# A change to a kernel

A Trainium2 kernel in raw Bass. Each change is traced through the code before it is run; then its result is given, and at the end why.

## The inputs

From the reference program:

~~~python
kernel_name = 'mk_adaln_ffn_d2_seqx_r8_e472f6'
~~~

The reference program's inputs, by name, type and shape:

~~~text
x: float32 [32, 128, 128]
cond_1024: float32 [32, 128]
L0_cond_gate_w: float32 [384, 4]
L0_cond_gate_b: float32 [4]
L0_cond_time_w: float32 [128, 8]
L0_cond_time_b: float32 [8]
L0_cond_ew1: float32 [4, 128, 512]
L0_cond_eb1: float32 [4, 512]
L0_cond_ew2: float32 [4, 512, 128]
L0_cond_eb2: float32 [4, 128]
L0_cond_sw1: float32 [128, 512]
L0_cond_sb1: float32 [512]
L0_cond_sw2: float32 [512, 128]
L0_cond_sb2: float32 [128]
L0_ffn_w_router: float32 [128, 8]
L0_ffn_w_gating: float32 [128, 8]
L0_ffn_w_gate: float32 [8, 128, 512]
L0_ffn_w_up: float32 [8, 128, 512]
L0_ffn_w_down: float32 [8, 512, 128]
L1_cond_W_router: float32 [8, 256]
L1_cond_router_bias: float32 [8]
L1_cond_s_w1: float32 [2, 256, 128]
L1_cond_s_w3: float32 [2, 256, 128]
L1_cond_s_w2: float32 [2, 128, 256]
L1_cond_r_w1: float32 [8, 128, 128]
L1_cond_r_w2: float32 [8, 128, 128]
L1_ffn_U1: float32 [128, 32]
L1_ffn_V1: float32 [32, 512]
L1_ffn_b1: float32 [512]
L1_ffn_U2: float32 [512, 32]
L1_ffn_V2: float32 [32, 128]
L1_ffn_b2: float32 [128]
~~~

## The kernel

This version passes the check below. Parts that the changes do not touch are left out, as marked.

~~~python
from contextlib import ExitStack
import concourse.bass as bass
from concourse import mybir
ALU = mybir.AluOpType
ACT = mybir.ActivationFunctionType
F32 = mybir.dt.float32
F32R = mybir.dt.float32r
AX = mybir.AxisListType.X
P = 128
NB = 32
NT = NB * P
BLK = 512
NBLK = NT // BLK
SEG = (0, 42, 86, 128)
LATE = NBLK - 3
LAG = 5
NH = LAG + 1
NS = 4
NG = 3
NZ = 4
NO = 2
WARM = 2
SM = {}
_at = 0
for _name, _n in [("gw", 12), ("tw", 8), ("wrx", 8), ("wrt", 8), ("rw", 16), ("gb", 4), ("tb", 8), ("rb", 8),
                  ("sb1", 4), ("sb2", 1), ("b1", 4), ("b2", 1), ("cond", 32), ("desc8", 8),
                  ("group", 13), ("m2", 1), ("slot", 68), ("upto", 160), ("tri32", 32), ("sample", 128),
                  ("ident", 128), ("ones", 128)]:
    SM[_name] = (_at, _at + _n)
    _at += _n
SMALL = _at
SOON = SM["m2"][1]
AW = 1024
BW = 1536
UP = 2048
DN = 1536
FW = 1184
BIG = 3e38
FULL, HALVES = 13, 8
NGRP = FULL + HALVES
NPAIR = 4 * FULL + 2 * HALVES
def group_order():
    full = [(4 * i, 4, i) for i in range(FULL)]
    half = [(4 * FULL + 2 * i, 2, FULL + i) for i in range(HALVES)]
    return [(full if c == "F" else half).pop(0) for c in "HFFFHFHFFHFHFFHFFHFFH"]
GROUPS = group_order()
FRONT = 6
UROW = 1024 + 4
DROW = 1024 + 1 + P
NR = 3
LOW = slice(64, 96)
class Item:
    def __init__(self, kind, blk, ex, f, last):
        self.kind, self.blk, self.ex, self.f, self.last = kind, blk, ex, f, last
        self.cols = GROUPS[blk][1] * P if kind == "G" else BLK
        self.inplace = kind in "AG" or (kind == "F" and blk >= LATE and f % 2 == 1)
class Order:
    def __init__(self, sem):
        self.sem, self.at = sem, {}
    def add(self, key):
        self.at[key] = len(self.at) + 1
    def of(self, key):
        return self.sem, self.at[key]
def plan():
    items = []
    for blk in range(FRONT):
        items += [Item("A", blk, 0, f, f == 3) for f in range(4)]
    for g in range(NGRP):
        items += [Item("G", g, 0, f, f == 3) for f in range(4)]
    for blk in range(FRONT, NBLK):
        items += [Item("A", blk, 0, f, f == 3) for f in range(4)]
    for ex in range(8):
        for blk in range(NBLK):
            items += [Item("B", blk, ex, f, f == 3) for f in range(4)]
    def shared(blk):
        return [Item("S", blk, f // 2, f % 2, False) for f in range(4)]
    def routed(blk):
        return [Item("R", blk, e, 0, e == 7) for e in range(8)]
    def final(blk):
        return [Item("F", blk, 0, f, f == 3) for f in range(4)]
    for b in range(0, NBLK, 2):
        items += shared(b) + shared(b + 1)
        for f in (b - 2, b - 1):
            if 0 <= f < LATE:
                items += final(f)
        items += routed(b) + routed(b + 1)
    for b in range(LATE, NBLK):
        items += final(b)
    return items
def bc(ap, axis, shape):
    return ap.unsqueeze(axis).to_broadcast(shape)
def build(nc, x_d, small_d, pack_d, wa_d, wb_d, wc_d, wf_d, scr_d, wup_d, wdown_d, out_d):
    with ExitStack() as ctx:
        def sb(name, shape, dt=F32, c=None):
            return (c or ctx).enter_context(nc.sbuf_tensor(name, shape, dt))
        def sem(name):
            return ctx.enter_context(nc.semaphore(name))
        XT = sb("XT", [P, NBLK, BLK])
        XHL = sb("XHL", [P, NBLK, 2, BLK], F32R)
        XH, XL = XHL[:, :, 0, :], XHL[:, :, 1, :]
        XSAMPLE = XT[:, :, :].rearrange("p b n -> p (b n)").rearrange("p (s t) -> p s t", t=P)
# ... lines 102 to 104 left out
        ST = sb("ST", [P, 2, BW])
        CWB = sb("CWB", [P, 2, 4 * BLK])
        HH = sb("HH", [P, NH, BLK], F32R)
        HL = sb("HL", [P, NH, BLK], F32R)
        TMP = sb("TMP", [P, 2, BLK])
        CB = sb("CB", [P, 2, BLK])
        LR = sb("LR", [P, NB, 16])
        TP = sb("TP", [P, NB, 8])
        Gs = sb("Gs", [P, 3, NB])
        Wseg = sb("Wseg", [P, 3, 4])
        WR = sb("WR", [P, 2, 8], F32R)
        RZ = sb("RZ", [P, 2, 224], F32R)
        small4 = sb("small4", [P, 16, 4])
        pairs = sb("pairs", [P, 2, 4, NPAIR])
        WP = sb("WP", [P, NPAIR])
# ... lines 120 to 130 left out
        GX = sb("GX", [P, NR, BLK], F32, actx)
        GHL = sb("GHL", [P, 2, 2, BLK], F32R, actx)
        AC = sb("AC", [P, NB + 4, P], F32, actx)
        WAS = sb("WAS", [P, 2, 2, 512], F32R, actx)
        GWU = sb("GWU", [P, NR, UROW], F32R, actx)
        GWD = sb("GWD", [P, NR, DROW], F32R, actx)
        WM = sb("WM", [P, 2, BLK], F32, actx)
        actx.close()
        Hf = sb("Hf", [P, NS, BLK])
        FOLD = sb("FOLD", [P, 12, 32])
        WBH1 = sb("WBH1", [P, BW], F32R)
        WBL1 = sb("WBL1", [P, BW], F32R)
        WCH = sb("WCH", [P, UP], F32R)
        WCL = sb("WCL", [P, UP], F32R)
        V2S = sb("V2S", [P, P], F32R)
        V1S = sb("V1S", [P, BLK], F32R)
        Sg = sb("Sg", [P, NG, BLK])
        WD = sb("WD", [P, 12, 4, 32], F32R)
        U2S = sb("U2S", [P, 4, 4, 32], F32R)
        PH = sb("PH", [P, BLK], F32R)
        PS = sb("PS", [P, 2, BLK], F32R)
        QS = sb("QS", [P, BLK], F32R)
        ps = [ctx.enter_context(nc.psum_tensor(f"ps{i}", [P, BLK], F32)) for i in range(8)]
        WBH, WBL = [WBH0, WBH1], [WBL0, WBL1]
        zb, ob, ab = ps[0:NZ], ps[NZ:NZ + NO], ps[NZ + NO:8]
        def S(name):
            return sm[:, SM[name][0]:SM[name][1]]
        def col(name, i=0):
            a = SM[name][0] + i
            return sm[:, a:a + 1]
        f_x = [sem(f"f_x{i}") for i in range(NBLK)]
        f_sm, f_sm2, f_pack = sem("f_sm"), sem("f_sm2"), sem("f_pack")
        f_st = [sem("f_st0"), sem("f_st1")]
        f_wa = [sem(f"f_wa{i}") for i in range(5)]
        f_scr = [[sem(f"f_scr{i}{g}") for g in range(2)] for i in range(2)]
        f_cw = [sem("f_cw0"), sem("f_cw1")]
        f_first = [sem(f"f_first{i}") for i in range(4)]
        f_wex = [sem(f"f_wex{i}") for i in range(4)]
        f_gx, f_gu, f_gd = [[sem(f"{n}{i}") for i in range(NR)] for n in ("f_gx", "f_gu", "f_gd")]
        f_gate = [sem(f"f_gate{i}") for i in range(8)]
        f_out = [sem(f"f_out{i}") for i in range(NBLK)]
        s_zero = sem("s_zero")
        s_warm = sem("s_warm")
        s_z = sem("s_z")
        s_down = sem("s_down")
        s_small = sem("s_small")
        s_act = sem("s_act")
        s_prod = sem("s_prod")
        s_gated = sem("s_gated")
        s_hi_act, s_hi_dve = sem("s_hi_act"), sem("s_hi_dve")
        s_lo_dve, s_lo_pool = sem("s_lo_dve"), sem("s_lo_pool")
        s_wa_hi, s_wa_lo, s_wa0_lo = sem("s_wa_hi"), sem("s_wa_lo"), sem("s_wa0_lo")
        s_w_hi, s_w_lo, s_u2 = sem("s_w_hi"), sem("s_w_lo"), sem("s_u2")
        s_fold, s_wd = sem("s_fold"), sem("s_wd")
        s_x_hi, s_x_lo0, s_x_lo, s_x_end = sem("s_x_hi"), sem("s_x_lo0"), sem("s_x_lo"), sem("s_x_end")
        s_a_hi, s_a_lo = sem("s_a_hi"), sem("s_a_lo")
# ... lines 187 to 195 left out
        items = plan()
        slots = len(items) + LAG + 20
        for k, it in enumerate(items):
# ... lines 199 to 201 left out
        for n, it in enumerate(real):
# ... lines 203 to 205 left out
        for it in real:
# ... lines 207 to 209 left out
        def done(kind, blk, ex, f):
            return pos[kind, blk, ex, f].d
        t_g = done("G", NGRP - 1, 0, 3)
        t_a = [max(t_g, done("A", b, 0, 3)) for b in range(NBLK)]
        t_b = [done("B", b, 7, 3) for b in range(NBLK)]
        t_c = [done("R", b, 7, 0) for b in range(NBLK)]
        t_f = [done("F", b, 0, 3) for b in range(NBLK)]
        def when(times, after=0):
            return {t + after: b for b, t in enumerate(times)}
# ... lines 219 to 250 left out
        split_x = {0: (2, 3), 7: (4,), 17: (5,)}
        g_in, g_best, g_top, g_exp, g_sort, g_count, g_key, g_past, g_table = 9, 10, 11, 12, 13, 13, 14, 15, 18
        g_index, g_sum, g_gate, g_both, g_gates, g_weight = 18, 20, 21, 22, 24, 25
        split_end = {pos["G", g, 0, 2].k: s for g, s in ((2, (6, 0)), (3, (6, 1)), (7, (7, 0)), (8, (7, 1)))}
        split_g = {pos["G", g - 1, 0, 0].k if g else pos["G", 0, 0, 0].k - 1: g for g in range(NGRP)}
        first_b = [pos["B", 0, ex, 0].k for ex in range(8)]
        text = first_b[2]
        fill_b = {pos["G", 8, 0, 0].k: 0, first_b[0] + LAG + 10: 1}
        fill_b |= {first_b[ex - 1] + 2: ex for ex in range(2, 8)}
        split_wb = {t + 7 + k: (ex, k) for t, ex in fill_b.items() if ex for k in range(3)}
        split_wb |= {pos["G", g, 0, 2].k: (0, k) for k, g in enumerate((12, 13, 15))}
        c0 = first_b[1] + LAG + 12
        fill_c = {c0: 0, c0 + 1: 1, c0 + 4: 2, c0 + 6: 3}
        split_wc = {c0 + 2: (0, 0), c0 + 3: (0, 512), c0 + 4: (1, 0), c0 + 5: (1, 512)}
        split_v1, stack_u2, split_v2 = c0 + 9, c0 + 10, c0 + 11
        fold, folded = c0 + 13, c0 + 14
        read = {}
        for it in real:
            if it.last and it.kind in "AGB":
                late = 3 if (it.kind, it.blk, it.ex) == ("B", 0, 0) else 0
                read.setdefault(it.d + late, []).append(it)
        z_users = []
        for k in range(slots):
            if k < len(items) and items[k]:
                it = items[k]
                it.z = []
                for j in range(2 if it.kind in "BS" else 1):
                    it.z.append(len(z_users))
                    z_users.append((it, j))
        n_prod, n_gated = {}, {}
        hi, lo = {}, {}
        n_hi_act = n_hi_dve = n_lo_dve = n_lo_pool = 0
        for it in real:
            if it.kind in "BS":
                n_prod[it.n] = len(n_prod) + 1
            if it.kind == "R":
                n_gated[it.n] = len(n_gated) + 1
            it.hi_act = it.kind in "BS" or (it.kind in "AG" and it.k % (8 if it.k < 16 else 4) != 0) or (
                it.kind == "F" and (it.f == 1 if it.blk >= LATE else it.k % 2 == 1)) or (it.kind == "R" and it.ex % 4 != 3)
            it.lo_pool = (it.kind == "B" and it.k % 4 == 1) or (
                it.kind == "F" and (not it.inplace if it.blk >= LATE else it.k % 2 == 1)) or (
                it.kind == "R" and it.ex % 4 != 1) or (it.kind == "S" and it.blk // 2 == 1)
            if it.hi_act:
                n_hi_act += 1
                hi[it.n] = s_hi_act, n_hi_act
            else:
                n_hi_dve += 1
                hi[it.n] = s_hi_dve, n_hi_dve
            if it.lo_pool:
                n_lo_pool += 1
                lo[it.n] = s_lo_pool, n_lo_pool
            else:
                n_lo_dve += 1
                lo[it.n] = s_lo_dve, n_lo_dve
        def hidden(it):
            if it.kind in "AGF":
                return s_act, it.n + 1
            return (s_gated, n_gated[it.n]) if it.kind == "R" else (s_prod, n_prod[it.n])
        def hidden_place(it):
            return zb[it.z[0] % NZ][:, 0:it.cols] if it.inplace else Hf[:, it.n % NS, :]
        def z_free(z):
            it, j = z_users[z]
            if it.kind == "R":
                return s_gated, n_gated[it.n]
            if it.inplace:
                return lo[it.n]
            return (s_act, it.n + 1) if j == 0 else (s_prod, n_prod[it.n])
        def sg_free(it):
            n = it.n - NG
            while n >= 0:
                if real[n].kind in "BS":
                    return hidden(real[n])
                n -= NG
            return None
        units = {}
        for it in real:
            if it.kind != "F":
                key = (it.kind, it.blk, it.ex) if it.kind in "AGB" else ("C", it.blk)
                it.new = key not in units
                it.u = units.setdefault(key, len(units))
            else:
                it.new = it.f == 0
        n_units_ab = NBLK + NGRP + 8 * NBLK
        def o_free(u):
            return (s_fin, u + 1) if u < n_units_ab else (s_ps, u - n_units_ab + 1)
        t_of = {}
        for it in real:
            if it.kind in "GB" and it.last:
                t_of[it.kind, it.blk, it.ex] = len(t_of)
        def acc_done(t):
            return s_acc, sum(GROUPS[g][1] for g in range(min(t + 1, NGRP))) + max(0, t + 1 - NGRP)
        def acc_a(b):
            return acc_done(NGRP - 1) if b < FRONT else (s_fin, pos["A", b, 0, 3].u + 1)
# ... lines 344 to 348 left out
        for k in range(slots):
# ... lines 350 to 409 left out
            if LAG <= k < len(items) + LAG and items[k - LAG] and items[k - LAG].kind == "F":
                if items[k - LAG].new and items[k - LAG].blk < NBLK - 1:
                    ab_of["Q", items[k - LAG].blk] = len(ab_of)
            if k in split_wb:
# ... lines 414 to 422 left out
        ab_user = {i: key for key, i in ab_of.items()}
        def ab_bank(key):
            return ab[ab_of[key] % 2]
        def ab_free(key):
            user = ab_user[ab_of[key] - 2]
            if user == "gl":
                user = "t"
            if user == "pick":
                user = "B", "turn", 1
            if user[1:2] == ("four",):
                return s_four, 1 if user[0] == "A" else 2
            if user[1:2] == ("logits",):
                user = user[0], 7
            if user[:2] == ("A", "half"):
                user = "A", 4 * user[2] + 3
            return ab_done.of(user)
        def q_bank(b):
            if b == NBLK - 1:
                return ob[(pos["R", b, 7, 0].u + 1) % NO]
            return ab_bank(("Q", b))
        def pick_place(g):
            v = lambda a: a.rearrange("p (t e) -> p t e", e=8)
            if g:
                return [v(ab_bank("pick")[:, i * 128:i * 128 + 128]) for i in range(3)]
            return v(q2[:, 0:128]), v(q2[:, 128:256]), v(q3[:, 128:256])
        def ph_free(key):
            before = [k for k, v in ph.at.items() if v == ph.at[key] - 1]
            if not before:
                return None
            return (s_ps, before[0][1] + 1) if before[0][0] == "P" else ab_done.of(before[0])
        st_fills = [[], []]
        for k in sorted([*fill_b, *fill_c]):
            if k in fill_b:
                st_fills[fill_b[k] % 2].append(("B", fill_b[k]))
            else:
                st_fills[fill_c[k] % 2].append(("C", fill_c[k]))
        st_count = {key: i + 1 for fills in st_fills for i, key in enumerate(fills)}
        for key in st_fills[1]:
            st_count[key] += 1
        def st_split(key):
            if key[0] == "B":
                return w_lo.of(("B", key[1], 2))
            return [w_lo.of(("C", 0, 512)), w_lo.of(("C", 1, 512)), small.of("fold"), w_hi.of("v2")][key[1]]
        last_a = pos["A", NBLK - 1, 0, 3].n + 1
        load_x = {pos["G", g - NR, 0, 1].k: g for g in range(NR, NGRP)}
        load_u = {pos["G", g - NR, 0, 3].k + 1: g for g in range(NR, NGRP)}
        load_d = {pos["G", g - NR, 0, 3].k + LAG + 1: g for g in range(NR, NGRP)}
        gate_slots = {}
        for b in range(NBLK):
            for ex in range(8):
                free = pos["R", b - 1, ex, 0].k if b else done("B", 4 * (ex // 4) + 3, 7, 3)
                gate_slots.setdefault(max(scr_slots["B", b // 4], free) + 1, []).append((b, ex))
        def gate_place(ex):
            return CWB[:, ex // 4, (ex % 4) * BLK:(ex % 4) * BLK + BLK]
        stage_a = [ST[:, 0, 0:AW], ST[:, 1, 0:AW], CWB[:, 0, 0:AW], CWB[:, 0, AW:2 * AW], CWB[:, 1, 0:AW]]
        def tokens(it, part):
            return GHL[:, it.blk % 2, part, 0:it.cols] if it.kind == "G" else XHL[:, it.blk, part, :]
        def tokens_loaded(g):
            return f_gx[g % NR], 16 * sum(GROUPS[i][1] for i in range(g % NR, g + 1, NR))
        def up_weights(it, j):
            if it.kind in "AG":
                a = it.f * P
                wh, wl = expert_weights(0 if it.kind == "A" else it.blk % NR + 1, 0)
                return wh[:, a:a + P], wl[:, a:a + P]
            if it.kind == "B":
                a = j * 512 + it.f * P
                return WBH[it.ex % 2][:, a:a + P], WBL[it.ex % 2][:, a:a + P]
            a = it.ex * 512 + j * 256 + it.f * P if it.kind == "S" else 1024 + it.ex * P
            return WCH[:, a:a + P], WCL[:, a:a + P]
        def down_weights(it):
            if it.kind in "AG":
                a = it.f * P
                wh, wl = expert_weights(0 if it.kind == "A" else it.blk % NR + 1, 1)
                return wh[:, a:a + P], wl[:, a:a + P]
            a = 1024 + it.f * P
            return WBH[it.ex % 2][:, a:a + P], WBL[it.ex % 2][:, a:a + P]
        def expert_weights(i, h):
            if i == 0:
                return WAS[:, h, 0, :], WAS[:, h, 1, :]
            w = (GWD if h else GWU)[:, (i - 1) % NR, :]
            return w[:, 0:512], w[:, 512:1024]
        def biases(g):
            return GWU[:, g % NR, 1024:UROW].bitcast(F32)
        def result_bias(g):
            return GWD[:, g % NR, 1024:1025].bitcast(F32)
        def result_mask(g):
            return GWD[:, g % NR, 1025:DROW].bitcast(F32)
        def block_sums(b):
            return AC[:, 4 * b:4 * b + 4, :].rearrange("p s t -> p (s t)")
        def low_weights(it):
            i = 2 * it.ex + it.f if it.kind == "S" else 4 + it.ex
            return (WD[:, i, :, :] if it.kind in "SR" else U2S[:, it.f, :, :]).rearrange("p r c -> p (r c)")
        def sync_program(e):
            e.dma_start(XT[:, 0, :], x_d[:, 0:BLK]).then_inc(f_x[0], 16)
            e.dma_start(stage_a[0][:, 0:512], wa_d[:, 0:512]).then_inc(f_wa[0], 16)
            e.dma_start(sm[:, 0:SOON], small_d[:, 0:SOON]).then_inc(f_sm, 16)
            e.dma_start(stage_a[0][:, 512:AW], wa_d[:, 512:AW]).then_inc(f_wa[1], 16)
            for b in range(1, NBLK):
                e.dma_start(XT[:, b, :], x_d[:, b * BLK:(b + 1) * BLK]).then_inc(f_x[b], 16)
            e.dma_start(stage_a[1], wa_d[:, AW:2 * AW]).then_inc(f_st[1], 16)
            for i in range(2, 5):
# ... lines 524 to 528 left out
            for k in range(slots):
# ... lines 530 to 586 left out
                if k in fill_b:
                    ex = fill_b[k]
                    slot = ex % 2
                    if ex > 1:
                        i = st_fills[slot].index(("B", ex))
                        e.wait_ge(*st_split(st_fills[slot][i - 1]))
                        if st_fills[slot][i - 1] == ("C", 3):
                            e.wait_ge(*small.of("fold"))
                            e.wait_ge(s_u2, 4)
                    elif ex == 1:
                        e.wait_ge(s_wa_lo, 3)
                    else:
                        e.wait_ge(s_wa_lo, 1)
                        e.wait_ge(s_wa0_lo, 1)
                    e.dma_start(ST[:, slot, :], wb_d[ex]).then_inc(f_st[slot], 16)
                if k in turned_b:
                    g = turned_b[k]
                    e.wait_ge(*ab_done.of(("B", "turn", g)))
                    e.dma_start(scr_d[1, g], q3[:, 0:P]).then_inc(f_scr[1][g], 16)
                if k in fill_c:
                    i = fill_c[k]
                    slot = i % 2
                    j = st_fills[slot].index(("C", i))
                    e.wait_ge(*st_split(st_fills[slot][j - 1]))
                    if i < 2:
                        e.dma_start(ST[:, slot, 0:1024], wc_d[:, i * 1024:i * 1024 + 1024]).then_inc(f_st[slot], 16)
                    elif i == 2:
                        e.dma_start(ST[:, slot, 0:DN], wc_d[:, UP:UP + DN]).then_inc(f_st[slot], 16)
                    else:
                        e.dma_start(ST[:, slot, 0:FW], wf_d).then_inc(f_st[slot], 16)
                if k in add_y:
                    b = add_y[k]
                    e.wait_ge(*ab_done.of(("y", b)))
                    e.dma_start(out_d[:, b * BLK:b * BLK + BLK], CB[:, b % 2, :]).then_inc(f_out[b], 16)
                if LAG <= k < len(items) + LAG and items[k - LAG]:
                    it = items[k - LAG]
                    if it.kind == "B" and it.last and it.blk % 4 == 3 and it.ex < 7:
                        g = it.blk // 4
                        e.wait_ge(s_fin, it.u + 1)
                        src = scr_d[0, g].rearrange("(e t) k -> e (t k)", e=8)[it.ex + 1].partition_broadcast(P)
                        e.dma_start(CWB[:, g, :], src).then_inc(f_cw[g], 16)
            for b in range(NBLK):
                e.wait_ge(f_out[b], 16)
        def indices(engine, g, a, b, most):
            _, v = nc.values_load_multi_w_load_instructions(
                index[0:1, GROUPS[g][2], a:b], engines=(engine,), min_val=0, max_val=most,
                skip_runtime_bounds_check_because="the table counts 32 samples and 4 experts and is clamped")
            return v
        def sources(g):
            return indices(mybir.EngineType.SP, g, 0, GROUPS[g][1], NB - 1) + indices(mybir.EngineType.SP, g, 4, 5, 3)
        def load_tokens(e, g, v):
            for j in range(GROUPS[g][1]):
                e.dma_start(GX[:, g % NR, j * P:j * P + P],
                            XSAMPLE[:, bass.ds(v[j], 1), :].rearrange("p s t -> p (s t)")).then_inc(f_gx[g % NR], 16)
        def load_up(e, g, v):
            e.dma_start(GWU[:, g % NR, :].bitcast(F32),
                        wup_d[bass.ds(v[-1], 1)].rearrange("x p n -> (x p) n")).then_inc(f_gu[g % NR], 16)
        def load_down(e, g, v):
            e.dma_start(GWD[:, g % NR, :].bitcast(F32),
                        wdown_d[bass.ds(v[-1], 1)].rearrange("x p n -> (x p) n")).then_inc(f_gd[g % NR], 16)
        def tensor_program(e):
# ... lines 648 to 651 left out
            for k in range(slots):
                if k == g_in:
                    bk = ab_bank("gl")
                    e.wait_ge(s_gp, 1)
                    e.matmul(bk[0:NB, 4:12], sc[:, :], S("tw"), start=True, stop=True)
# ... lines 657 to 685 left out
                if k == text + 2:
                    e.wait_ge(*ab_free("text"))
                    e.wait_ge(s_gp, 2)
                    e.matmul(ab_bank("text")[:, 0:256], S("ones"), q0[:, 0:256], start=True, stop=True).then_inc(
                        s_small, 1)
                if k in route_a:
# ... lines 692 to 700 left out
                if k in turn_a:
                    g = turn_a[k]
                    e.wait_ge(*ab_free(("A", "turn", g)))
                    e.wait_ge(s_q4, 1 + g)
                    e.transpose(ab_bank(("A", "turn", g))[:, 0:P], q4[:, :], S("ident")).then_inc(s_small, 1)
                if k in route_b:
                    b = route_b[k]
# ... lines 708 to 717 left out
                if k in four:
# ... lines 719 to 721 left out
                    e.wait_ge(s_rz, 3 if layer == "A" else 5)
                    e.wait_ge(s_a_hi if layer == "A" else s_b_hi, NBLK)
                    e.wait_ge(s_a_lo if layer == "A" else s_b_lo, NBLK)
                    for q in range(4):
                        w = RZ[:, 0 if layer == "A" else 1, 96 - 32 * q:224 - 32 * q]
# ... lines 727 to 737 left out
                if k in turn_b:
                    g = turn_b[k]
                    e.wait_ge(*ab_free(("B", "turn", g)))
                    e.wait_ge(s_q4, 3 + g)
                    e.transpose(ab_bank(("B", "turn", g))[:, 0:P], q4[:, :], S("ident")).then_inc(s_small, 1)
                if k == fold:
                    bk = ab_bank("fold")
# ... lines 745 to 761 left out
        def up(e, it):
            for j, z in enumerate(it.z):
# ... lines 764 to 783 left out
                if it.kind == "S" and it.blk == 0 and fresh:
                    e.wait_ge(*w_hi.of("v2"))
                    e.wait_ge(s_u2, 4)
                if fresh and it.kind == "A":
                    if it.blk < NBLK - 2:
# ... lines 789 to 793 left out
                if fresh and it.kind == "S":
                    e.wait_ge(s_b_hi, it.blk + 1)
                e.matmul(o, wh, tokens(it, 0), start=True, stop=False)
                if it.kind == "A" and it.blk == 0 and it.f == 0:
                    e.wait_ge(s_wa0_lo, 1)
                if it.kind == "B" and it.blk == 0 and it.f == 0:
                    e.wait_ge(*w_lo.of(("B", it.ex, j)))
                e.matmul(o, wl, tokens(it, 0), start=False, stop=False)
                if fresh and it.kind == "A":
                    if it.blk == 0:
                        e.wait_ge(s_x_lo0, 1)
                    elif it.blk < NBLK - 2:
                        e.wait_ge(s_x_lo, it.blk)
                    else:
# ... lines 808 to 811 left out
                    e.wait_ge(s_a_lo, it.blk + 1)
                if fresh and it.kind == "S":
                    e.wait_ge(s_b_lo, it.blk + 1)
                e.matmul(o, wh, tokens(it, 1), start=False, stop=True).then_inc(s_z, 1)
        def down(e, it):
            hs, n = it.n % NH, it.cols
            if it.kind in "SRF":
                bk = q_bank(it.blk) if it.kind == "F" else ob[it.u % NO]
                if it.new and it.kind == "F" and it.blk == NBLK - 1:
                    e.wait_ge(s_ps, it.blk)
                elif it.new and it.kind == "F":
                    e.wait_ge(*ab_free(("Q", it.blk)))
                elif it.new:
                    e.wait_ge(*o_free(it.u - NO))
                    e.wait_ge(s_wd, 4)
                w = low_weights(it)
                e.wait_ge(*hi[it.n])
                e.matmul(bk[:, :], w, HH[:, hs, :], start=it.new, stop=False)
                e.wait_ge(*lo[it.n])
                e.matmul(bk[:, :], w, HL[:, hs, :], start=False, stop=it.last).then_inc(s_down, 1)
                return
            bk = ob[it.u % NO]
            if it.new and it.u >= NO:
                e.wait_ge(*o_free(it.u - NO))
            wh, wl = down_weights(it)
            if it.kind == "A" and it.blk == 0 and it.f == 0:
                e.wait_ge(s_wa_hi, 2)
            if it.kind == "G" and it.f == 0:
                e.wait_ge(f_gd[it.blk % NR], 16 * (it.blk // NR + 1))
            if it.kind == "B" and it.blk == 0 and it.f == 0:
                e.wait_ge(*w_hi.of(("B", it.ex, 2)))
            e.wait_ge(*hi[it.n])
            e.matmul(bk[:, 0:n], wh, HH[:, hs, 0:n], start=it.new, stop=False)
            if it.kind == "A" and it.blk == 0 and it.f == 0:
                e.wait_ge(s_wa_lo, 1)
            if it.kind == "B" and it.blk == 0 and it.f == 0:
                e.wait_ge(*w_lo.of(("B", it.ex, 2)))
            e.matmul(bk[:, 0:n], wl, HH[:, hs, 0:n], start=False, stop=False)
            e.wait_ge(*lo[it.n])
            e.matmul(bk[:, 0:n], wh, HL[:, hs, 0:n], start=False, stop=it.last).then_inc(s_down, 1)
        def scalar_program(e):
            e.wait_ge(s_zero, 1)
# ... lines 854 to 863 left out
            for k in range(slots):
# ... lines 865 to 886 left out
                if k in four_copy:
                    layer = four_copy[k]
                    e.wait_ge(*small.of((layer, "four")))
                    e.activation(CB[:, 0, :], ab_bank((layer, "four", 1))[:, :], ACT.Copy).then_inc(s_four, 1)
                if k in soft_b:
                    g = soft_b[k]
                    e.wait_ge(*ab_done.of(("B", 4 * g + 3)))
                    e.activation(pick_place(g)[0], LR[:, 16 * g:16 * g + 16, 0:8], ACT.Sigmoid).then_inc(s_exp, 1)
                if k in low_rank:
                    b = low_rank[k]
                    e.wait_ge(s_down, pos["R", b, 7, 0].n + 1)
                    if ph_free(("P", b)):
                        e.wait_ge(*ph_free(("P", b)))
                    e.activation(PH[:, :], ob[pos["R", b, 7, 0].u % NO][:, :], ACT.Copy).then_inc(s_ph, 1)
                if k in read_q:
                    b = read_q[k]
                    e.wait_ge(s_down, pos["F", b, 0, 3].n + 1)
                    e.wait_ge(*ph_free(("Q", b)))
                    e.activation(PH[:, :], q_bank(b)[:, :], ACT.Copy).then_inc(s_ph, 1)
# ... lines 906 to 912 left out
                if k < len(items) and items[k]:
# ... lines 914 to 916 left out
                    if it.kind in "AGF":
                        if not it.inplace:
                            e.wait_ge(*lo[it.n - NS])
                        if it.kind == "F":
                            bias = col("b1", it.f)
# ... lines 922 to 934 left out
                if 1 <= k <= len(items) and items[k - 1] and items[k - 1].hi_act:
                    it = items[k - 1]
                    e.wait_ge(*hidden(it))
                    if it.n >= NH:
                        e.wait_ge(s_down, it.n - NH + 1)
                    e.activation(HH[:, it.n % NH, 0:it.cols], hidden_place(it), ACT.Copy).then_inc(s_hi_act, 1)
                for it in read.get(k, ()):
                    if it.kind == "A" and it.blk < FRONT:
                        e.wait_ge(s_down, it.n + 1)
                        e.activation(block_sums(it.blk), ob[it.u % NO][:, :], ACT.Identity,
                                     bias=col("sb2")).then_inc(s_fin, 1)
        def vector_program(e):
            n_chain = [0]
            def link(i):
                n_chain[0] += 1
                i.then_inc(s_chain, 1)
            def after():
                e.wait_ge(s_chain, n_chain[0])
            def gates(k):
# ... lines 954 to 989 left out
                if k == text + 4:
                    e.wait_ge(*small.of("text"))
                    e.tensor_copy(TP[:, :, :], ab_bank("text")[:, 0:256].rearrange("p (b e) -> p b e", e=8)).then_inc(
                        s_ab, 1)
                if k == g_best:
# ... lines 995 to 1033 left out
                    def before(out, number):
                        wide = bc(bc(number, 1, [NB, 5, 4]), 3, shape)
                        link(e.tensor_tensor(more, wide, upto, ALU.is_gt))
                        after()
                        link(e.tensor_reduce(out, more.rearrange("p a e j -> p a (e j)"), AX, ALU.add))
                        after()
# ... lines 1040 to 1131 left out
            def soft(g, k):
# ... lines 1133 to 1168 left out
                if k == 10:
                    e.wait_ge(*small.of(("A", "turn", g)))
                    e.tensor_copy(q3[:, 0:P], ab_bank(("A", "turn", g))[:, 0:P]).then_inc(s_ab, 1)
            def choose(g, k):
                s3 = [P, 16, 8]
# ... lines 1174 to 1231 left out
                if k == 9:
                    e.wait_ge(*small.of(("B", "turn", g)))
                    e.tensor_copy(q3[:, 0:P], ab_bank(("B", "turn", g))[:, 0:P]).then_inc(s_ab, 1)
            def finish(it):
                bk = ob[it.u % NO]
                e.wait_ge(s_down, it.n + 1)
                if it.kind == "A":
                    e.wait_ge(*acc_done(NGRP - 1))
# ... lines 1240 to 1253 left out
                else:
# ... lines 1255 to 1258 left out
                    elif it.blk % 4 == 0:
                        e.wait_ge(f_cw[g], 16 * (it.ex + g))
                    e.tensor_tensor(TMP[:, t % 2, :], bk[:, :], q, ALU.mult).then_inc(s_fin, 1)
            e.wait_ge(f_x[0], 16)
            e.tensor_copy(XH[:, 0, :], XT[:, 0, :]).then_inc(s_x_hi, 1)
# ... lines 1264 to 1270 left out
            for k in range(slots):
# ... lines 1272 to 1322 left out
                if k in split_wb:
# ... lines 1324 to 1326 left out
                    if ex >= 2:
                        e.wait_ge(s_down, pos["B", NBLK - 1, ex - 2, 3].n + 1)
                    elif ex == 1:
                        e.wait_ge(s_a_lo, NBLK)
                        e.wait_ge(*small.of(("A", 3)))
                    e.tensor_copy(WBH[ex % 2][:, c], ST[:, ex % 2, c]).then_inc(s_w_hi, 1)
                if k in split_wc:
                    i, a = split_wc[k]
                    o = i * 1024 + a
                    e.wait_ge(f_st[i], 16 * st_count["C", i])
                    e.wait_ge(s_down, last_a)
                    e.tensor_copy(WCH[:, o:o + 512], ST[:, i, a:a + 512]).then_inc(s_w_hi, 1)
                if k == split_v1:
                    e.wait_ge(f_st[1], 16 * st_count["C", 3])
                    link(e.tensor_copy(V1S[:, :], ST[:, 1, 32:544]))
                    after()
                    e.tensor_tensor(V1S[LOW, :], ST[LOW, 1, 32:544], V1S[LOW, :].bitcast(F32), ALU.subtract).then_inc(
                        s_w_hi, 1)
                if k == folded:
                    bk = ab_bank("fold")
                    e.wait_ge(*small.of("fold"))
                    e.tensor_scalar(FOLD[:, 0:4, :], bk[:, 0:128].rearrange("p (i c) -> p i c", c=32), 0.125, None,
# ... lines 1349 to 1351 left out
                if k == split_v2:
                    link(e.tensor_copy(V2S[:, :], ST[:, 1, 1056:1184]))
                    after()
                    e.tensor_tensor(V2S[LOW, :], ST[LOW, 1, 1056:1184], V2S[LOW, :].bitcast(F32),
                                    ALU.subtract).then_inc(s_w_hi, 1)
                if k in low_rank:
                    b = low_rank[k]
                    e.wait_ge(*ph.of(("P", b)))
                    if b >= 2:
                        e.wait_ge(s_z, pos["F", b - 2, 0, 3].z[0] + 1)
                    e.scalar_tensor_tensor(out=PS[:, b % 2, :], in0=PH[:, :].bitcast(F32), scalar=col("m2"),
                                           in1=ob[pos["R", b, 7, 0].u % NO][:, :], op0=ALU.mult,
                                           op1=ALU.add).then_inc(s_ps, 1)
                if k in read_q:
                    b = read_q[k]
                    e.wait_ge(*ph.of(("Q", b)))
                    if b:
                        e.wait_ge(*small.of(("y", b - 1)))
                    e.scalar_tensor_tensor(out=QS[:, :], in0=PH[:, :].bitcast(F32), scalar=col("m2"),
                                           in1=q_bank(b)[:, :], op0=ALU.mult, op1=ALU.add).then_inc(s_ab, 1)
                if k in add_y:
                    b = add_y[k]
                    e.wait_ge(*small.of(("y", b)))
                    if b >= 2:
                        e.wait_ge(f_out[b - 2], 16)
                    e.scalar_tensor_tensor(out=CB[:, b % 2, :], in0=ab_bank(("y", b))[:, :], scalar=col("b2"),
                                           in1=XT[:, b, :], op0=ALU.add, op1=ALU.add).then_inc(s_ab, 1)
                if k < len(items) and items[k] and items[k].kind in "BS":
                    it = items[k]
                    z = it.z[1]
                    e.wait_ge(s_act, it.n + 1)
                    e.wait_ge(s_z, z + 1)
                    e.wait_ge(*lo[it.n - NS])
                    e.tensor_tensor(Hf[:, it.n % NS, :], zb[z % NZ][:, :], Sg[:, it.n % NG, :], ALU.mult).then_inc(
                        s_prod, 1)
                if k < len(items) and items[k] and items[k].kind == "R":
                    it = items[k]
                    e.wait_ge(s_act, it.n + 1)
                    e.wait_ge(f_gate[it.ex], 16 * (it.blk + 1))
                    e.wait_ge(*lo[it.n - NS])
                    e.tensor_tensor(Hf[:, it.n % NS, :], zb[it.z[0] % NZ][:, :], gate_place(it.ex),
                                    ALU.mult).then_inc(s_gated, 1)
                if 1 <= k <= len(items) and items[k - 1]:
                    it = items[k - 1]
                    c = slice(0, it.cols)
                    h, f, l = HH[:, it.n % NH, c], hidden_place(it), HL[:, it.n % NH, c]
                    if not it.hi_act:
                        e.wait_ge(*hidden(it))
                        if it.n >= NH:
                            e.wait_ge(s_down, it.n - NH + 1)
                        e.tensor_copy(h, f).then_inc(s_hi_dve, 1)
                    if not it.lo_pool:
                        e.wait_ge(*hi[it.n])
                        e.tensor_tensor(l, f, h.bitcast(F32), ALU.subtract).then_inc(s_lo_dve, 1)
                for it in read.get(k, ()):
                    if not (it.kind == "A" and it.blk < FRONT):
                        finish(it)
        def gpsimd_program(e):
# ... lines 1410 to 1417 left out
            for k in range(slots):
# ... lines 1419 to 1430 left out
                    e.tensor_copy(XH[:, b, :], XT[:, b, :]).then_inc(s_x_hi, 1)
                    e.wait_ge(s_x_hi, b + 1)
                    e.tensor_tensor(XL[:, b, :], XT[:, b, :], XH[:, b, :].bitcast(F32), ALU.subtract).then_inc(s_x_lo, 1)
                if k in split_wb:
                    ex, j = split_wb[k]
                    c = slice(j * 512, j * 512 + 512)
                    e.wait_ge(*w_hi.of(("B", ex, j)))
                    e.tensor_tensor(WBL[ex % 2][:, c], ST[:, ex % 2, c], WBH[ex % 2][:, c].bitcast(F32),
                                    ALU.subtract).then_inc(s_w_lo, 1)
                if k in split_wc:
                    i, a = split_wc[k]
                    o = i * 1024 + a
                    e.wait_ge(*w_hi.of(("C", i, a)))
                    e.tensor_tensor(WCL[:, o:o + 512], ST[:, i, a:a + 512], WCH[:, o:o + 512].bitcast(F32),
                                    ALU.subtract).then_inc(s_w_lo, 1)
                if k == stack_u2:
                    u2 = ST[:, 1, 544:1056].rearrange("p (f r c) -> p f r c", f=4, r=4)
                    e.wait_ge(f_st[1], 16 * st_count["C", 3])
                    for r in range(3):
                        e.tensor_copy(U2S[:, :, r, :], u2[:, :, r, :]).then_inc(s_u2, 1)
                    e.wait_ge(s_u2, 1)
                    e.tensor_tensor(U2S[:, :, 3, :], u2[:, :, 3, :], U2S[:, :, 0, :].bitcast(F32),
                                    ALU.subtract).then_inc(s_u2, 1)
                if k == folded + 1:
                    e.wait_ge(s_fold, 1)
                    e.wait_ge(*ab_done.of("fold"))
                    for r in range(3):
                        e.tensor_copy(WD[:, :, r, :], FOLD[:, :, :]).then_inc(s_wd, 1)
                    e.wait_ge(s_wd, 1)
                    e.tensor_tensor(WD[:, :, 3, :], FOLD[:, :, :], WD[:, :, 0, :].bitcast(F32),
                                    ALU.subtract).then_inc(s_wd, 1)
                if LAG <= k < len(items) + LAG and items[k - LAG] and items[k - LAG].kind == "G" and items[k - LAG].f == 1:
                    g = items[k - LAG].blk
                    first, n, _ = GROUPS[g]
                    shape = [P, n, P]
                    if g == 0:
                        e.wait_ge(*ab_done.of("t"))
                    if g >= 2:
                        e.wait_ge(s_fin, pos["G", g - 2, 0, 3].u + 1)
# ... lines 1470 to 1474 left out
                if k in split_g:
# ... lines 1476 to 1479 left out
                    e.tensor_tensor(GHL[:, g % 2, 1, c], GX[:, g % NR, c], GHL[:, g % 2, 0, c].bitcast(F32),
                                    ALU.subtract).then_inc(s_g_lo, 1)
                if 1 <= k <= len(items) and items[k - 1] and items[k - 1].lo_pool:
                    it = items[k - 1]
                    e.wait_ge(*hi[it.n])
                    e.tensor_tensor(HL[:, it.n % NH, :], Hf[:, it.n % NS, :], HH[:, it.n % NH, :].bitcast(F32),
                                    ALU.subtract).then_inc(s_lo_pool, 1)
                for it in read.get(k, ()):
                    if it.kind == "G":
# ... lines 1489 to 1492 left out
                        for j in range(GROUPS[it.blk][1]):
                            acc = AC[:, bass.ds(v[j], 1), :].rearrange("p s t -> p (s t)")
                            e.tensor_tensor(acc, acc, TMP[:, t % 2, j * P:j * P + P], ALU.add).then_inc(s_acc, 1)
                    if it.kind == "B":
                        t = t_of["B", it.blk, it.ex]
                        e.wait_ge(s_fin, it.u + 1)
                        e.wait_ge(*acc_done(t - 1))
                        e.tensor_tensor(XT[:, it.blk, :], XT[:, it.blk, :], TMP[:, t % 2, :], ALU.add).then_inc(
                            s_acc, 1)
        block = ctx.enter_context(nc.Block())
        @block.sync
        def _(e):
            sync_program(e)
        @block.tensor
        def _(e):
            tensor_program(e)
        @block.scalar
        def _(e):
            scalar_program(e)
        @block.vector
        def _(e):
            vector_program(e)
        @block.gpsimd
        def _(e):
            gpsimd_program(e)
def kernel(**inputs):
# ... lines 1519 to 1524 left out
    def rows(w):
        return w.reshape(-1, P, w.shape[-1]).transpose(1, 0, 2).reshape(P, -1)
    def cols(v):
        return v.reshape(-1, P).T
    def every(v):
        return np.broadcast_to(v.reshape(1, -1), (P, v.size))
# ... lines 1531 to 1563 left out
    u2 = rows(np.tile(a["L1_ffn_U2"], (1, 4)))
    wf = [a["L1_ffn_U1"], np.tile(a["L1_ffn_V1"], (4, 1)), u2, np.tile(a["L1_ffn_V2"], (4, 1))]
    nc = bacc.Bacc("TRN2", target_bir_lowering=False, num_devices=1)
    arrays, args = {}, []
    for name, v in [("x", x), ("small", small), ("pack", pack), ("wa", np.concatenate(wa, 1)), ("wb", wb),
# ... lines 1569 to 1571 left out
        args.append(nc.dram_tensor(f"in_{name}_dram", v.shape, mybir.dt.from_np(v.dtype), kind="ExternalInput").ap())
    args.append(nc.dram_tensor("scratch", (2, 2, P, P), F32, kind="Internal").ap())
    args.append(nc.dram_tensor("expert_up", (4, P, UROW), F32, kind="Internal").ap())
    args.append(nc.dram_tensor("expert_down", (4, P, DROW), F32, kind="Internal").ap())
    args.append(nc.dram_tensor("out_0_dram", (P, NT), F32, kind="ExternalOutput").ap())
# ... lines 1577 to 1582 left out
~~~

## The check

Each version is built for the chip and then run in the instruction-level simulator with its race detector on. The run must end, and the outputs must be finite and agree with the reference within bounds. A version can fail by a data race, a semaphore race, a deadlock, NaN or inf, wrong values, a read of memory that it has not written, or a refusal by the build. The simulator fills memory that was never written with NaN and refuses most reads of bytes that still belong to an earlier tile. The race detector takes semaphore waits and drains, with what follows from them, as order. Queue order serves between TensorE's matmuls and transposes, except in the row-tile case below; on another engine it does not order a compute instruction's write after an earlier compute instruction's read, whatever the distance. It also counts as data races, when nothing orders them, two engines on one PSUM bank and 32-partition quadrant, reads included; two matmuls from different row tiles of one tiling mode into one bank and quadrant; and two Pool instructions in which different Q7 cores both read or both write the same 16 partitions, the cores being counted from each operand's start partition. A wait on an engine's compute instruction covers its earlier compute instructions. Most reads of SBUF or PSUM bytes last written under another tensor's name are refused, padding included.

## Change 1, to the kernel above

~~~diff
--- before.py
+++ after.py
@@ -53,7 +53,8 @@
     def __init__(self, kind, blk, ex, f, last):
         self.kind, self.blk, self.ex, self.f, self.last = kind, blk, ex, f, last
         self.cols = GROUPS[blk][1] * P if kind == "G" else BLK
-        self.inplace = kind in "AG" or (kind == "F" and blk >= LATE and f % 2 == 1)
+        self.whole = kind == "F" and (blk == NBLK - 1 or (blk >= LATE and f % 2 == 1))
+        self.inplace = kind in "AG"
 class Order:
     def __init__(self, sem):
         self.sem, self.at = sem, {}
@@ -152,6 +153,7 @@
         QS = sb("QS", [P, BLK], F32R)
         ps = [ctx.enter_context(nc.psum_tensor(f"ps{i}", [P, BLK], F32)) for i in range(8)]
         WBH, WBL = [WBH0, WBH1], [WBL0, WBL1]
+        U2F = ST[:, 1, 0:512]
         zb, ob, ab = ps[0:NZ], ps[NZ:NZ + NO], ps[NZ + NO:8]
         def S(name):
             return sm[:, SM[name][0]:SM[name][1]]
@@ -168,6 +170,7 @@
         f_wex = [sem(f"f_wex{i}") for i in range(4)]
         f_gx, f_gu, f_gd = [[sem(f"{n}{i}") for i in range(NR)] for n in ("f_gx", "f_gu", "f_gd")]
         f_gate = [sem(f"f_gate{i}") for i in range(8)]
+        f_u2 = sem("f_u2")
         f_out = [sem(f"f_out{i}") for i in range(NBLK)]
         s_zero = sem("s_zero")
         s_warm = sem("s_warm")
@@ -263,6 +266,7 @@
         fill_c = {c0: 0, c0 + 1: 1, c0 + 4: 2, c0 + 6: 3}
         split_wc = {c0 + 2: (0, 0), c0 + 3: (0, 512), c0 + 4: (1, 0), c0 + 5: (1, 512)}
         split_v1, stack_u2, split_v2 = c0 + 9, c0 + 10, c0 + 11
+        whole_u2 = t_b[7] + 40
         fold, folded = c0 + 13, c0 + 14
         read = {}
         for it in real:
@@ -285,10 +289,14 @@
                 n_prod[it.n] = len(n_prod) + 1
             if it.kind == "R":
                 n_gated[it.n] = len(n_gated) + 1
+            if it.whole:
+                it.hi_act = it.lo_pool = False
+                lo[it.n] = s_down, it.n + 1
+                continue
             it.hi_act = it.kind in "BS" or (it.kind in "AG" and it.k % (8 if it.k < 16 else 4) != 0) or (
-                it.kind == "F" and (it.f == 1 if it.blk >= LATE else it.k % 2 == 1)) or (it.kind == "R" and it.ex % 4 != 3)
+                it.kind == "F" and it.blk < LATE and it.k % 2 == 1) or (it.kind == "R" and it.ex % 4 != 3)
             it.lo_pool = (it.kind == "B" and it.k % 4 == 1) or (
-                it.kind == "F" and (not it.inplace if it.blk >= LATE else it.k % 2 == 1)) or (
+                it.kind == "F" and (it.blk == LATE if it.blk >= LATE else it.k % 2 == 1)) or (
                 it.kind == "R" and it.ex % 4 != 1) or (it.kind == "S" and it.blk // 2 == 1)
             if it.hi_act:
                 n_hi_act += 1
@@ -436,6 +444,8 @@
             if user[:2] == ("A", "half"):
                 user = "A", 4 * user[2] + 3
             return ab_done.of(user)
+        def out_place(b):
+            return (CB if b % 4 < 2 else TMP)[:, b % 2, :]
         def q_bank(b):
             if b == NBLK - 1:
                 return ob[(pos["R", b, 7, 0].u + 1) % NO]
@@ -614,10 +624,13 @@
                         e.dma_start(ST[:, slot, 0:DN], wc_d[:, UP:UP + DN]).then_inc(f_st[slot], 16)
                     else:
                         e.dma_start(ST[:, slot, 0:FW], wf_d).then_inc(f_st[slot], 16)
+                if k == whole_u2:
+                    e.wait_ge(*st_split(st_fills[1][-1]))
+                    e.dma_start(U2F, wf_d[:, 544:1056]).then_inc(f_u2, 16)
                 if k in add_y:
                     b = add_y[k]
                     e.wait_ge(*ab_done.of(("y", b)))
-                    e.dma_start(out_d[:, b * BLK:b * BLK + BLK], CB[:, b % 2, :]).then_inc(f_out[b], 16)
+                    e.dma_start(out_d[:, b * BLK:b * BLK + BLK], out_place(b)).then_inc(f_out[b], 16)
                 if LAG <= k < len(items) + LAG and items[k - LAG]:
                     it = items[k - LAG]
                     if it.kind == "B" and it.last and it.blk % 4 == 3 and it.ex < 7:
@@ -824,6 +837,12 @@
                 elif it.new:
                     e.wait_ge(*o_free(it.u - NO))
                     e.wait_ge(s_wd, 4)
+                if it.whole:
+                    e.wait_ge(s_u2, 5)
+                    e.wait_ge(*hidden(it))
+                    e.matmul(bk[:, :], U2F[:, it.f * P:it.f * P + P], Hf[:, it.n % NS, :], start=it.new,
+                             stop=it.last).then_inc(s_down, 1)
+                    return
                 w = low_weights(it)
                 e.wait_ge(*hi[it.n])
                 e.matmul(bk[:, :], w, HH[:, hs, :], start=it.new, stop=False)
@@ -1372,9 +1391,9 @@
                 if k in add_y:
                     b = add_y[k]
                     e.wait_ge(*small.of(("y", b)))
-                    if b >= 2:
-                        e.wait_ge(f_out[b - 2], 16)
-                    e.scalar_tensor_tensor(out=CB[:, b % 2, :], in0=ab_bank(("y", b))[:, :], scalar=col("b2"),
+                    if b >= 4:
+                        e.wait_ge(f_out[b - 4], 16)
+                    e.scalar_tensor_tensor(out=out_place(b), in0=ab_bank(("y", b))[:, :], scalar=col("b2"),
                                            in1=XT[:, b, :], op0=ALU.add, op1=ALU.add).then_inc(s_ab, 1)
                 if k < len(items) and items[k] and items[k].kind in "BS":
                     it = items[k]
@@ -1391,7 +1410,7 @@
                     e.wait_ge(*lo[it.n - NS])
                     e.tensor_tensor(Hf[:, it.n % NS, :], zb[it.z[0] % NZ][:, :], gate_place(it.ex),
                                     ALU.mult).then_inc(s_gated, 1)
-                if 1 <= k <= len(items) and items[k - 1]:
+                if 1 <= k <= len(items) and items[k - 1] and not items[k - 1].whole:
                     it = items[k - 1]
                     c = slice(0, it.cols)
                     h, f, l = HH[:, it.n % NH, c], hidden_place(it), HL[:, it.n % NH, c]
@@ -1443,6 +1462,9 @@
                     e.wait_ge(*w_hi.of(("C", i, a)))
                     e.tensor_tensor(WCL[:, o:o + 512], ST[:, i, a:a + 512], WCH[:, o:o + 512].bitcast(F32),
                                     ALU.subtract).then_inc(s_w_lo, 1)
+                if k == whole_u2 + 2:
+                    e.wait_ge(f_u2, 16)
+                    e.memset(U2F.rearrange("p (f r c) -> p f r c", f=4, r=4)[:, :, 3, :], 0.0).then_inc(s_u2, 1)
                 if k == stack_u2:
                     u2 = ST[:, 1, 544:1056].rearrange("p (f r c) -> p f r c", f=4, r=4)
                     e.wait_ge(f_st[1], 16 * st_count["C", 3])
~~~

### Trace

1. The hunks in order.
 - `Item`: adds `whole` and removes late F items from `inplace`. NBLK = 8 and LATE = 5, so whole means F5.1, F5.3, F6.1, F6.3 and F7.0 to F7.3.
 - `U2F = ST[:, 1, 0:512]`, fp32.
 - Semaphore `f_u2`.
 - Slot `whole_u2 = t_b[7] + 40`.
 - Whole items: no hi/lo split, `lo[it.n] = s_down, it.n + 1`. The engine choice for other late F items changes.
 - `out_place(b)`: CB or TMP.
 - Sync: a DMA into U2F, and the output DMA source changes.
 - Tensor `down`: one fp32 matmul from U2F and Hf.
 - Vector: `add_y` writes `out_place(b)` and waits `f_out[b - 4]`. Whole items are skipped in the split.
 - Pool: memset of U2F's r = 3 columns, fifth increment of `s_u2`.

2. Does the new DMA overwrite ST slot 1 while it is still read? `first_b[ex]` rises by 32 per expert. Slot 1 is filled by B1, C1 (`c0 + 1`), C3 (`c0 + 6`, that is `first_b[1]` + 23), then B3 (`first_b[2] + 2`), B5, B7. So `st_fills[1][-1]` is ("B", 7), and the wait is `w_lo.of(("B", 7, 2))`. Pool's third subtract reads ST[:, 1, 1024:1536]. The wait covers Pool's two earlier ones, and each follows its `w_hi` wait, so Vector's reads are covered too. U2F lies inside 1536 columns. The V1, V2 and U2 reads belong to C3, and B3's fill waits for `small.of("fold")`, `s_u2` 4 and `w_hi.of("v2")`. Ordered.

3. Who writes U2F before its first read? The DMA brings `wf_d[:, 544:1056]`, the range that `stack_u2` reads as u2. Both sides are [128, 512] fp32. Pool at `whole_u2 + 2` waits `f_u2` 16, the single DMA's full count, then zeroes `[:, :, 3, :]`. Tensor waits `s_u2` 5. The name is ST throughout, so no byte belongs to another tensor.

4. Is `s_u2` ambiguous? Three copies and one subtract give 4, all on Pool at `stack_u2`; the memset is on Pool much later. A wait on 4 is met after the first four, since Pool's earlier instructions are covered by a later one. The wait on 5 needs every increment. No other increment of `s_u2` is printed. `f_u2` has one incrementer and one waiter.

5. Is slot `whole_u2` reached before the first use? After the last B item come 128 S, R and F items. F5 starts after S (32), R (64) and F0 to F4 (20), which is item 116. Slot +40 and +42 lie well before it, and within `slots`. The sync wait at +40 concerns expert 7's weights, used long before.

6. Are the values right? u2 is U2 tiled four times, so each f has 128 columns as r, c. The split form puts rounded weights in r = 0, 1, 2 and the remainder in r = 3. The whole form puts full weights in r = 0, 1, 2 and zero in r = 3. After `m2` and the LOW rows of V2S, rows 0, 1 and 2 carry q's high part, low part and high part against V2's remainder, while row 3 adds the remainder product. Full weights in rows 0 to 2 with zero in row 3 give the same total. In F5 and F6 the f = 0, 2 items are split and f = 1, 3 whole; both sum linearly into the bank. The exact value of `m2` is set in omitted lines, but the sum does not depend on the change.

7. Is the matmul legal? Stationary [128, 128] fp32 and moving [128, 512] fp32 go into one 2 KiB fp32 bank, as the Trainium skill's PSUM page allows for one matmul. `ones` by `q0` is already an fp32 matmul. For F5 the bank is opened by f = 0 with `start=True`, and f = 1 has `start=False`. For F7 f = 0 is whole and uses `start=it.new`. Each whole item still increments `s_down` once, so its numbering holds.

8. Which waits does the early return skip? `hi[it.n]` and `lo[it.n]`; it waits `hidden(it)` = `s_act`, n + 1 instead, which covers the activation's write of Hf. The bank waits for `it.new` stand above the new branch. `hi` has no entry for whole items: Scalar needs `hi_act`, Pool needs `lo_pool`, and Vector tests `not whole`. None looks it up.

9. Are Hf slots reused safely? Scalar now waits `lo[it.n - NS]` for every late F item. F6.1 waits for F5.1's `s_down`, F6.3 for F5.3, F7.1 for F6.1, F7.3 for F6.3. F7.0 waits for F6.0's Vector subtract, which follows its copy. F5.0 to F5.3 wait for R items. The output expression is in the omitted part of scalar_program and is not guessed; the printed guard assumes Hf. `z_free` becomes `s_act`, n + 1 for these, right once the activation has read the bank.

10. HH and HL reuse: F6.0 and F6.2 go to Vector for both parts. The copy waits `s_down`, n - 5, and the subtract waits `s_hi_dve`. F5.0 and F5.2 go to Pool for lo, reading Hf at full 512 width. All ordered.

11. Can the tighter wait deadlock? Let F5.0 be at slot a. F6.1's activation (slot a + 5) needs down(F5.1), issued by Tensor at slot a + 6, beside up(F6.2). That up needs the bank of F5.2, freed by an earlier activation, and `s_ps` 7. F6.3 needs slot a + 8; up(F7.0) there needs `s_ps` 8. low_rank for block 7 follows down(R7.7) at a + 4. If its Scalar part came after slot a + 7 the cycle would close, but the old version also needed it for up(F7.0), and it follows `t_c`; its exact slot is in the omitted lines.

12. F7.1 (slot a + 9) needs down(F6.1) at Tensor slot a + 10. Could y for block 5 stand before that and wait for read_q at Scalar slot a + 10? That takes both in one slot, with y two slots after F5.3's down at a + 8. read_q precedes the activation within a Scalar slot, so a read_q at a + 9 or earlier is free, and y at a + 11 or later is free. Only an exact coincidence would block, and the slot tables are not printed. F7.3 needs down(F6.3) at a + 12, and y for block 6 must follow that down anyway.

13. TMP as output buffer: b = 2, 3 and 6, 7. Last use in layer B is t = 84 in TMP 0 and t = 83 in TMP 1, read by Pool's add. Is Vector's write for y 2 after that read? `add_y` waits `small.of(("y", 2))` from Tensor. Before it Tensor waited `s_b_hi` and `s_b_lo` at NBLK in `four`, and block 7's split needs the final XT, thus Pool's last add. That closes for printed users; omitted router scratch lines could name TMP, which nothing printed suggests.

14. Output reuse: b = 4 writes CB 0 after `f_out[0]`, b = 6 writes TMP 0 after `f_out[2]`, b = 7 TMP 1 after `f_out[3]`. b = 2 and 3 have no output predecessor. CB 0's `four_copy` use precedes b = 0 as before. The DMA and Vector use the same function.

15. Weighing: no printed line gives a fault. The riskiest new access is the U2F load over ST slot 1, closed by `e.wait_ge(*st_split(st_fills[1][-1]))` with `e.wait_ge(s_u2, 5)` for the reader. Next is the `s_down` wait on Scalar, one slot ahead of Tensor, where a hang would need an unlucky unseen slot. The forecast is a pass.

Verdict before the run: it passes the check (chance of passing: 82 in 100).

### Result

The version passed the check. It also gave the right result on a Trainium2 chip.

## Why change 1 passed

A near version failed with a data race:

~~~text
RaceCondition: Single-core race (core 0)
WRITE(ST) without proper synchronization with prior op WRITE(ST) which is Pool instruction #190, but this WRITE is only synchronized with Pool instructions through #189. The current op is SDMA packets on HWDGE queue of SP (qSPDynamicHW) engines 0,1,2,3,4,5,6,7,8,9,10,11,12,13,14,15 (#153 on engine 0).
Prior Instruction I-14275 :  PL Memset wait:S[s_u2]>=4 out=[dt.float32@ST_set+2176:[[3072, 128], [128, 4], [1, 32]]] mode=Const constant=0  update:S[s_u2]++1
[cut]
~~~

From that version to this one (the hunks that bear on the fault; 2 others are left out):

~~~diff
--- before.py
+++ after.py
@@ -154,4 +154,5 @@
         ps = [ctx.enter_context(nc.psum_tensor(f"ps{i}", [P, BLK], F32)) for i in range(8)]
         WBH, WBL = [WBH0, WBH1], [WBL0, WBL1]
+        U2F = ST[:, 1, 0:512]
         zb, ob, ab = ps[0:NZ], ps[NZ:NZ + NO], ps[NZ + NO:8]
         def S(name):
@@ -622,4 +625,7 @@
                     else:
                         e.dma_start(ST[:, slot, 0:FW], wf_d).then_inc(f_st[slot], 16)
+                if k == whole_u2:
+                    e.wait_ge(*st_split(st_fills[1][-1]))
+                    e.dma_start(U2F, wf_d[:, 544:1056]).then_inc(f_u2, 16)
                 if k in add_y:
                     b = add_y[k]
@@ -835,5 +841,5 @@
                     e.wait_ge(s_u2, 5)
                     e.wait_ge(*hidden(it))
-                    e.matmul(bk[:, :], ST[:, 1, 544 + it.f * P:544 + it.f * P + P], Hf[:, it.n % NS, :], start=it.new,
+                    e.matmul(bk[:, :], U2F[:, it.f * P:it.f * P + P], Hf[:, it.n % NS, :], start=it.new,
                              stop=it.last).then_inc(s_down, 1)
                     return
@@ -1457,4 +1463,7 @@
                     e.tensor_tensor(WCL[:, o:o + 512], ST[:, i, a:a + 512], WCH[:, o:o + 512].bitcast(F32),
                                     ALU.subtract).then_inc(s_w_lo, 1)
+                if k == whole_u2 + 2:
+                    e.wait_ge(f_u2, 16)
+                    e.memset(U2F.rearrange("p (f r c) -> p f r c", f=4, r=4)[:, :, 3, :], 0.0).then_inc(s_u2, 1)
                 if k == stack_u2:
                     u2 = ST[:, 1, 544:1056].rearrange("p (f r c) -> p f r c", f=4, r=4)
@@ -1465,6 +1474,4 @@
                     e.tensor_tensor(U2S[:, :, 3, :], u2[:, :, 3, :], U2S[:, :, 0, :].bitcast(F32),
                                     ALU.subtract).then_inc(s_u2, 1)
-                    e.wait_ge(s_u2, 4)
-                    e.memset(u2[:, :, 3, :], 0.0).then_inc(s_u2, 1)
                 if k == folded + 1:
                     e.wait_ge(s_fold, 1)
~~~

The place most easily broken is the lifetime of slot 1 of `ST`. In the near version Pool zeroed `u2[:, :, 3, :]` in the slot's 544:1056 columns as the fifth `s_u2` increment. The refill after C3, expert 3's `e.dma_start(ST[:, slot, :], wb_d[ex])`, waits for Pool's work on C3's data only by `e.wait_ge(s_u2, 4)`. The message names that pair: Pool #190, the memset at `ST_set+2176` (1536 + 544 + 96), against an SP DMA synchronised through #189. That the DMA is expert 3's is likely, as it is the fill with this wait. The fills of experts 3, 5 and 7 would also replace the weights long before the late F matmuls; not run.

This version moves the data past all that. `e.wait_ge(*st_split(st_fills[1][-1]))` is the wait on `("B", 7, 2)`, Pool's last read of the slot, and only then does `U2F` load. Pool waits `f_u2` 16 before its memset, which is again the fifth increment, and Tensor waits `s_u2` 5. No later `ST` fill exists in slot 1. With the memset gone from `stack_u2`, the old count of 4 again covers every Pool access to C3's data. The rule comes from the check and the message: a wait orders only what its count covers. The DMA page agrees that 16 means landed.

The trace in hindsight. The forecast was right. Steps 2 to 4 decided it: the load follows `("B", 7, 2)`, and `s_u2` reaches 5 only with the late memset. Recounts agree: C3 at `first_b[1]` + 23, F5.0 after 116 items, t = 84 and 83 for `TMP`, `s_down` n - 5. Step 11 on `s_ps` and the slot of `low_rank`, step 12 on the slots of `read_q` and y, step 13 on the wait before XT's split and on other uses of `TMP`, and step 6 on `m2` rested on left-out lines. The passing run settles the hang doubts of steps 11 and 12 and the `TMP` doubt; the values were also right on the chip.

To carry over. When a Pool write is added to a staging slot that DMAs refill, check that the next refill waits for the count including that write, and that no refill falls between the write and the last reader.
